# A change to a kernel

A Trainium2 kernel in Tile for eight cores. Each change is traced through the code before it is run; then its result is given, and at the end why.

## The inputs

From the reference program:

~~~python
kernel_name = 'mk_prb_d1_jaxref_r4_2f3741'
_drawn_inputs = setup_float32
def setup_float32(seed: int=0):
    np.random.seed(seed)
    _w = jnp.asarray
    def _L0_attn_setup():
        import jax, jax.numpy as jnp
        import numpy as np
        B, N, C, H = (8, 1024, 256, 16)
        D = C // H
        EPS = 1e-12
        def _l2norm(x):
            n = jnp.sqrt(jnp.sum(x * x, axis=-1, keepdims=True))
            return x / jnp.maximum(n, EPS)
        key = jax.random.key(0)
        ks = jax.random.split(key, 5)
        return {'x': jax.random.normal(ks[0], (B, N, C), dtype=jnp.float32), 'qkv_w': jax.random.normal(ks[1], (C, 3 * C), dtype=jnp.float32) * 0.02, 'qkv_b': jax.random.normal(ks[2], (3 * C,), dtype=jnp.float32) * 0.02, 'proj_w': jax.random.normal(ks[3], (C, C), dtype=jnp.float32) * 0.02, 'proj_b': jax.random.normal(ks[4], (C,), dtype=jnp.float32) * 0.02}
    _L0_attn_in = _L0_attn_setup()
    def _L0_ffn_setup():
        import jax, jax.numpy as jnp
        import numpy as np
        HIDDEN = 256
        INTER = 1024
        key = jax.random.key(0)
        k1, k2, k3, k4, k5 = jax.random.split(key, 5)
        hidden_states = jax.random.normal(k1, (4, 512, HIDDEN), dtype=jnp.float32)
        W1 = jax.random.normal(k2, (HIDDEN, INTER), dtype=jnp.float32) * (1.0 / np.sqrt(HIDDEN))
        b1 = jax.random.normal(k3, (INTER,), dtype=jnp.float32) * 0.02
        W2 = jax.random.normal(k4, (INTER, HIDDEN), dtype=jnp.float32) * (1.0 / np.sqrt(INTER))
        b2 = jax.random.normal(k5, (HIDDEN,), dtype=jnp.float32) * 0.02
        return {'hidden_states': hidden_states, 'W1': W1, 'b1': b1, 'W2': W2, 'b2': b2}
    _L0_ffn_in = _L0_ffn_setup()
    _d = {'L0_attn_x': _L0_attn_in['x'], 'L0_attn_qkv_w': _L0_attn_in['qkv_w'], 'L0_attn_qkv_b': _L0_attn_in['qkv_b'], 'L0_attn_proj_w': _L0_attn_in['proj_w'], 'L0_attn_proj_b': _L0_attn_in['proj_b'], 'L0_ffn_W1': _L0_ffn_in['W1'], 'L0_ffn_b1': _L0_ffn_in['b1'], 'L0_ffn_W2': _L0_ffn_in['W2'], 'L0_ffn_b2': _L0_ffn_in['b2']}
    _x0 = _d['L0_attn_x']
    _d['L0_attn_x'] = jax.random.normal(jax.random.fold_in(jax.random.key(0), 1), (8, 1024, 256), dtype=_x0.dtype)
    del _x0
    return _d
def setup_float32(seed=0):
    import zlib
    import numpy as np
    out = dict(_drawn_inputs(seed))
    spreads = {}
    factors = {'L0_attn_proj_b': 6.418, 'L0_ffn_b1': 8.0, 'L0_ffn_b2': 6.418}
    for name, (base, spread) in spreads.items():
        noise = np.random.default_rng([zlib.crc32(name.encode()), seed]).standard_normal(out[name].shape)
        drawn = base * np.exp(spread * noise) if base else spread * noise
        out[name] = jnp.asarray(drawn.astype(out[name].dtype))
    for name, factor in factors.items():
        out[name] = (out[name] * factor).astype(out[name].dtype)
    return out
def setup_inputs():
    return {k: jnp.asarray(v).astype(jnp.bfloat16) for k, v in setup_float32(0).items()}
~~~

## The kernel

This version passes the check below.

~~~python
import ml_dtypes
import numpy as np
import concourse.bass as bass
from concourse import mybir
from concourse.libnrt import PhysicalAddress, get_dma_mask_from_physical
from concourse.replica_groups import logical_to_physical_core_id
BF = mybir.dt.bfloat16
F32 = mybir.dt.float32
ACT = mybir.ActivationFunctionType
ALU = mybir.AluOpType
ET = mybir.EngineType
NT = 8
C = 256
GROUPS = ((0, 2), (2, 6), (6, 8))
CHUNKS = tuple((t, t + 1, t in (0, 5, 6, 7)) for t in range(NT))
ORDER = """
B1:O BN0:V AG0:V BN1:V SQ00:A RC00:V AG1:V NA00:V QB0:P:t KB0:P:q TR00:P:h SQ01:A RC01:V NA01:V
TR01:P:h TC00:A K00:P TC01:A K0:P BN3:V BN2:V AG3:V AG2:V SQ1:A BN5:V BN4:V RC1:V AG5:V KS0:A
KB1:P:q Q0:P AG4:V SQ2:A QA0:A QS0:O F00:P:k R00:A F01:P:h R01:A NA1:V NB1:V TR1:P:h F03:P:k
F04:P:t R03:A RC2:V NB2:V NA2:V TR2:P:k TC2:A TC1:V K1:P BN7:V BN6:V AG7:V AG6:V SQ3:A KR0:V
QB1:N:h Q1:P QA1:V F06:P:h R04:A RC3:V KS1:A KR1:V NB3:V NA3:V BS:O WV1:O X4:O KQ0:A KM0:O KI0:V
KH0:V F05:P:k R05:A R06:A F17:P:k F07:P:t WV0:O X0:O KQ1:A R07:A KM1:O X6:O X7:O KB2:P:h R17:A
K2:P KS2:A KB3:A:q F16:P:h TR3:P:k KI1:V TC3:V KR2:V QR0:V KH1:V F10:P:t R10:A KQ2:A KM2:O KI2:V
F14:P:k R14:A G0:P K3:P KS3:A KR3:V KH2:V X3:O R16:A QQ0:A QM0:O QI0:V KQ3:A F12:P:t F11:P:k
R11:A G1:P F15:P:q R15:A F21:P:k R21:A F13:P:h R13:A F02:P:k R02:A KM3:O KI3:V KH3:V G2:P G3:P
QS1:O QR1:V QQ1:A QB3:N:k QB2:N:h Q2:P QA2:V Q3:P QM1:V QI1:V GS:A KV:P:q R12:A YF1:P:h KVM:V
MP:P:t X5:O QS2:A QR2:V QQ2:A QA3:V X1:O QH0:O QT0:P:q YF0:P:h MC:A QC0:V YM1:P QM2:V QI2:V
YA1:V YM0:P YA0:V QS3:A QR3:V QH1:O QT1:P:q QC1:A YF2:P:t QH2:V YM2:P X2:O YA2:V YF3:P:k YM3:P
YA3:V QT2:P:t QC2:A YF4:P:k YM4:P F27:P:h YA4:V F26:P:q R26:V R27:A F22:P:h R22:A F23:P:t R23:V
QQ3:A QM3:V QI3:V QH3:V F25:P:k F24:P:k R25:A F20:P:h R20:A R24:A YF5:P:h YM5:P YA5:V QT3:P:t
QC3:A YF6:P:h YM6:P YA6:V YF70:P:q YM70:P YA70:V YF71:P:h YM71:P YA71:V
"""
def input_shard_spec():
    return {"L0_attn_x": (("core_a", "core_b", "hbm"), None, None)}
def kernel(tc, ins, outs):
    nc = tc.nc
    x = ins["L0_attn_x"]
    out = outs[0]
    xin = x[0, :, :].rearrange("(p t) c -> p t c", t=NT)
    outv = out[:, :, :].rearrange("b (p t) c -> p b t c", t=NT)
    qkv_w, qkv_b = ins["L0_attn_qkv_w"], ins["L0_attn_qkv_b"]
    wqkv_v = qkv_w[:, :].rearrange("(k p) c -> p k c", p=128)
    blk = np.kron(np.eye(8, dtype=np.float32), np.ones((16, 16), dtype=np.float32))
    mask_d = nc.inline_tensor(blk.astype(ml_dtypes.bfloat16), name="mask_tbl")
    with (
        tc.tile_pool(name="w", bufs=1) as wp,
        tc.tile_pool(name="act", bufs=1) as ap,
        tc.tile_pool(name="tmp", bufs=4) as tp,
        tc.tile_pool(name="ps2", bufs=2, space=bass.MemoryType.PSUM) as pp,
        tc.tile_pool(name="ps1", bufs=1, space=bass.MemoryType.PSUM) as pp1,
    ):
        every = ap.tile([128, 8, NT, C], BF, name="every")
        y = every[:, 0, :, :]
        with tc.collective(
            replica_groups=[list(range(8))], shared_outs=[every[:]], sems=sum(1 + s for *_, s in CHUNKS)
        ) as cc:
            xs = ap.tile([128, NT, C], BF, name="xs")
            wqk = wp.tile([128, 2, 512], BF, name="wqk")
            bqk = wp.tile([128, 512], BF, name="bqk")
            w1 = wp.tile([128, 2, 1024], BF, name="w1")
            b1 = wp.tile([128, 8], BF, name="b1")
            bpb = wp.tile([128, 2, 256], BF, name="bpb")
            wv0 = wp.tile([128, 2, 256], BF, name="wv0")
            wvl = wp.tile([128, 256], BF, name="wvl")
            mask = wp.tile([128, 128], BF, name="mask")
            w2 = wp.tile([128, 8, 256], BF, name="w2")
            wpj = wp.tile([128, 2, 256], BF, name="wpj")
            wv = wp.tile([128, 2, 256], BF, name="wv")
            wz = wp.tile([128, 512], BF, name="wz")
            ones = wp.tile([128, 128], BF, name="ones")
            eps = wp.tile([128, 1], F32, name="eps")
            zero = wp.tile([128, 1], F32, name="zero")
            warm_act = wp.tile([128, 1], F32, name="warm_act")
            ident = wp.tile([128, 128], BF, name="ident")
            b1f = wp.tile([128, 8], F32, name="b1f")
            bsum = wp.tile([128, 256], F32, name="bsum")
            xn = ap.tile([128, NT, C], BF, name="xn")
            xnT = ap.tile([128, 2, NT, 128], BF, name="xnT")
            qT = ap.tile([128, 2, NT, 128], BF, name="qT")
            hT = ap.tile([128, 8, NT, 128], BF, name="hT")
            xb = ap.tile([128, NT, C], F32, name="xb")
            M = wp.tile([128, 2, 256], BF, name="M")
            gt = pp1.tile([128, 2, 256], F32, name="gt")
            with tc.manual_schedule(engines={ET.PE, ET.Activation, ET.DVE, ET.Pool, ET.SP}):
                def bank(shape, dtype, tag):
                    pool = pp1 if tag == "t" else pp
                    return pool.tile(shape, dtype, name="ps_" + tag, tag=tag)
                def ld(dst, src):
                    nc.sync.dma_start(dst, src)
                def ldx(lo, hi):
                    ld(xs[:, lo:hi, :], xin[:, lo:hi, :])
                ldx(0, 1)
                ldx(1, 2)
                ld(bqk[:], qkv_b[0:512].unsqueeze(0).to_broadcast([128, 512]))
                ld(wqk[:], wqkv_v[:, :, 0:512])
                ldx(2, 4)
                w1_v = ins["L0_ffn_W1"][:, :].rearrange("(k p) c -> p k c", p=128)
                ldx(4, 6)
                ld(w1[:, :, 0:512], w1_v[:, :, 0:512])
                ld(w1[:, :, 512:1024], w1_v[:, :, 512:1024])
                ldx(6, 8)
                ld(
                    b1[:].rearrange("p (h k) -> p h k", h=2),
                    ins["L0_ffn_b1"][:].rearrange("(h p k) -> p h k", h=2, k=4),
                )
                ld(bpb[:, 0, :], ins["L0_attn_proj_b"][:].unsqueeze(0).to_broadcast([128, 256]))
                ld(bpb[:, 1, :], ins["L0_ffn_b2"][:].unsqueeze(0).to_broadcast([128, 256]))
                ld(wv0[:], wqkv_v[:, :, 512:768])
                ld(wvl[:], qkv_w[255:256, 512:768].to_broadcast([128, 256]))
                ld(wv[127:128, 1, :], qkv_b[512:768].unsqueeze(0))
                ld(
                    w2[:].rearrange("p (h k) c -> p h k c", h=2),
                    ins["L0_ffn_W2"][:, :].rearrange("(h p k) c -> p h k c", h=2, k=4),
                )
                ld(mask[:], mask_d[:, :])
                ld(wpj[:], ins["L0_attn_proj_w"][:, :].rearrange("(k p) c -> p k c", p=128))
                nc.vector.memset(wz[:], 0.0)
                nc.vector.memset(ones[:], 1.0 / 128.0)
                nc.vector.memset(eps[:], 1e-5)
                nc.vector.memset(zero[:], 0.0)
                nc.scalar.activation(warm_act[:], eps[:], ACT.Sqrt, bias=zero[:])
                nc.gpsimd.memset(ident[:], 1.0)
                nc.gpsimd.affine_select(
                    out=ident[:], in_=ident[:], compare_op=ALU.is_equal, fill=0.0, base=0,
                    pattern=[[-1, 128]], channel_multiplier=1,
                )
                for tag in "kkqqhh":
                    wps = bank([128, 512], F32, tag)
                    nc.tensor.matmul(wps[:], wz[:, 0:128], wz[:], start=True, stop=True)
                mv = [tp.tile([128, 2, 2], F32, name="mv") for _ in range(4)]
                rs = [tp.tile([128, 2], F32, name="rs") for _ in range(4)]
                nm = [tp.tile([128, 2], F32, name="nm") for _ in range(4)]
                sts, tps, kps, qps, qbs, sqk, sqq, kns, qns = ({} for _ in range(9))
                rks, rqs, hps, yps, misc = ({} for _ in range(5))
                q_bias = set()
                def copy(e, dst, src):
                    if e == "V":
                        nc.vector.tensor_copy(dst, src)
                    else:
                        nc.scalar.copy(dst, src)
                def heads(ap2):
                    return ap2.rearrange("p u (h d) -> p (u h) d", d=16)
                def per_head(r):
                    return r[:].unsqueeze(2).to_broadcast([128, 32, 16])
                def square(eng, out_t, in_t):
                    if eng == "A":
                        nc.scalar.activation(out_t, in_t, ACT.Square)
                    else:
                        eng = nc.vector if eng == "V" else nc.gpsimd
                        eng.tensor_tensor(out_t, in_t, in_t, op=ALU.mult)
                def op_BN(t, e):
                    sts[t] = tp.tile([128, 6], F32, name="st")
                    nc.vector.bn_stats(sts[t][:], xs[:, t, :])
                def op_AG(t, e):
                    nc.vector.bn_aggr(mv[t // 2][:, t % 2, :], sts[t][:])
                def norm_v(t, eng=nc.vector):
                    i, u = divmod(t, 2)
                    eng.tensor_scalar(
                        xn[:, t, :], xs[:, t, :], mv[i][:, u, 0:1], rs[i][:, u : u + 1],
                        op0=ALU.subtract, op1=ALU.mult,
                    )
                def op_SQ(i, e, u=slice(0, 2)):
                    nc.scalar.activation(rs[i][:, u], mv[i][:, u, 1], ACT.Sqrt, bias=eps[:])
                def op_RC(i, e, u=slice(0, 2)):
                    nc.vector.reciprocal(rs[i][:, u], rs[i][:, u])
                def op_NM(i, e):
                    nc.vector.scalar_tensor_tensor(
                        nm[i][:], mv[i][:, :, 0], -1.0, rs[i][:], op0=ALU.mult, op1=ALU.mult
                    )
                def op_NA(i, e):
                    norm_v(2 * i)
                def op_NB(i, e):
                    if e != "A":
                        norm_v(2 * i + 1, nc.vector if e == "V" else nc.gpsimd)
                    else:
                        nc.scalar.activation(
                            xn[:, 2 * i + 1, :], xs[:, 2 * i + 1, :], ACT.Identity,
                            bias=nm[i][:, 1:2], scale=rs[i][:, 1:2],
                        )
                def trans(key, src, ts, tag):
                    ps = tps[key] = bank([128, 2, 2, 128], BF, tag)
                    for u, t in enumerate(ts):
                        for k in range(2):
                            nc.tensor.transpose(
                                ps[:, k, u, :], src(t)[:, 128 * k : 128 * k + 128], ident[:]
                            )
                def op_TR(i, e, tag):
                    trans(("x", i), lambda t: xn[:, t, :], (2 * i, 2 * i + 1), tag)
                def op_TC(i, e):
                    copy(e, xnT[:, :, 2 * i : 2 * i + 2, :], tps["x", i][:])
                    nc.gpsimd.memset(xn[:, 2 * i : 2 * i + 2, 255:256], 1.0)
                def op_TR0(u, e, tag):
                    trans(("x0", u), lambda t: xn[:, t, :], (u,), tag)
                def op_TC0(u, e):
                    nc.scalar.copy(xnT[:, :, u, :], tps["x0", u][:, :, 0, :])
                    nc.gpsimd.memset(xn[:, u, 255:256], 1.0)
                def bias(ps, src, e):
                    b = src.unsqueeze(1).to_broadcast([128, 2, 256])
                    if e == "P":
                        nc.tensor.matmul(
                            ps[:], ones[:], b, start=True, stop=False, skip_group_check=True
                        )
                    else:
                        copy(e, ps[:], b)
                def op_KB(i, e, tag):
                    kps[i] = bank([128, 2, 256], F32, tag)
                    bias(kps[i], bqk[:, 256:512], e)
                def k_mm(i, u):
                    for j in range(2):
                        nc.tensor.matmul(
                            kps[i][:, u, :], xnT[:, j, 2 * i + u, :], wqk[:, j, 256:512],
                            start=False, stop=(j == 1), skip_group_check=True,
                        )
                def op_K(i, e):
                    for u in range(2):
                        k_mm(i, u)
                def op_QB(i, e, tag):
                    qps[i] = bank([128, 2, 256], F32, tag)
                    if e != "N":
                        bias(qps[i], bqk[:, 0:256], e)
                        q_bias.add(i)
                def op_Q(i, e):
                    for u in range(2):
                        for j in range(2):
                            nc.tensor.matmul(
                                qps[i][:, u, :], xnT[:, j, 2 * i + u, :], wqk[:, j, 0:256],
                                start=(j == 0 and i not in q_bias), stop=(j == 1),
                                skip_group_check=i in q_bias,
                            )
                def op_KS(i, e):
                    sqk[i] = tp.tile([128, 2, 256], BF, name="sqk")
                    square(e, sqk[i][:], kps[i][:])
                def reduce(r, sq):
                    nc.vector.tensor_reduce(
                        r[:], heads(sq[:]), axis=mybir.AxisListType.X, op=ALU.add
                    )
                def op_KR(i, e):
                    rks[i] = tp.tile([128, 32], F32, name="rk")
                    reduce(rks[i], sqk[i])
                def op_KQ(i, e):
                    nc.scalar.activation(rks[i][:], rks[i][:], ACT.Sqrt, bias=zero[:])
                def op_KM(i, e):
                    eng = nc.vector if e == "V" else nc.gpsimd
                    eng.tensor_scalar_max(rks[i][:], rks[i][:], 1e-12)
                def op_KI(i, e):
                    nc.vector.reciprocal(rks[i][:], rks[i][:])
                def op_KH(i, e):
                    kns[i] = tp.tile([128, 2, 256], BF, name="kn")
                    nc.vector.tensor_tensor(
                        heads(kns[i][:]), heads(kps[i][:]), per_head(rks[i]), op=ALU.mult
                    )
                def op_G(i, e):
                    for u in range(2):
                        t = 2 * i + u
                        for j in range(2):
                            nc.tensor.matmul(
                                gt[:, j, :], xn[:, t, 128 * j : 128 * j + 128], kns[i][:, u, :],
                                start=(t == 0 and j == 0), stop=(t == NT - 1),
                                skip_group_check=True,
                            )
                def op_QA(i, e):
                    qbs[i] = tp.tile([128, 2, 256], BF, name="qb")
                    if i in q_bias:
                        copy(e, qbs[i][:], qps[i][:])
                        return
                    nc.vector.tensor_tensor(
                        qbs[i][:], qps[i][:], bqk[:, 0:256].unsqueeze(1).to_broadcast([128, 2, 256]),
                        op=ALU.add,
                    )
                def op_QS(i, e):
                    sqq[i] = tp.tile([128, 2, 256], BF, name="sqq")
                    square(e, sqq[i][:], qbs[i][:])
                def op_QR(i, e):
                    rqs[i] = tp.tile([128, 32], F32, name="rq")
                    reduce(rqs[i], sqq[i])
                def op_QQ(i, e):
                    nc.scalar.activation(rqs[i][:], rqs[i][:], ACT.Sqrt, bias=zero[:])
                def op_QM(i, e):
                    eng = nc.vector if e == "V" else nc.gpsimd
                    eng.tensor_scalar_max(rqs[i][:], rqs[i][:], 1e-12)
                def op_QI(i, e):
                    nc.vector.reciprocal(rqs[i][:], rqs[i][:])
                def op_QH(i, e):
                    qns[i] = tp.tile([128, 2, 256], BF, name="qn")
                    eng = nc.vector if e == "V" else nc.gpsimd
                    eng.tensor_tensor(
                        heads(qns[i][:]), heads(qbs[i][:]), per_head(rqs[i]), op=ALU.mult
                    )
                def op_QT(i, e, tag):
                    trans(("q", i), lambda u: qns[i][:, u, :], (0, 1), tag)
                def op_QC(i, e):
                    copy(e, qT[:, :, 2 * i : 2 * i + 2, :], tps["q", i][:])
                def op_F(n, e, tag):
                    g, k = divmod(n, 10)
                    lo, hi = GROUPS[g]
                    h = hps[n] = bank([128, 4, 128], F32, tag)
                    for j in range(2):
                        nc.tensor.matmul(
                            h[:, 0 : hi - lo, :].rearrange("p a b -> p (a b)"),
                            w1[:, j, 512 * (k // 4) + k % 4 : 512 * (k // 4) + 512 : 4],
                            xnT[:, j, lo:hi, :].rearrange("p a b -> p (a b)"),
                            start=j == 0, stop=j == 1,
                        )
                def op_R(n, e):
                    g, k = divmod(n, 10)
                    lo, hi = GROUPS[g]
                    if e == "V":
                        nc.vector.tensor_scalar(
                            hT[:, k, lo:hi, :], hps[n][:, 0 : hi - lo, :], b1f[:, k : k + 1], 0.0,
                            op0=ALU.add, op1=ALU.max,
                        )
                    else:
                        nc.scalar.activation(
                            hT[:, k, lo:hi, :], hps[n][:, 0 : hi - lo, :], ACT.Relu,
                            bias=b1f[:, k : k + 1],
                        )
                def op_B(_, e):
                    nc.gpsimd.tensor_copy(b1f[:], b1[:])
                def op_BS(_, e):
                    nc.gpsimd.tensor_tensor(bsum[:], bpb[:, 0, :], bpb[:, 1, :], op=ALU.add)
                def op_WV(j, e):
                    n = 128 - j
                    nc.gpsimd.tensor_tensor(wv[:n, j, :], wv0[:n, j, :], wvl[:n], op=ALU.subtract)
                def op_X(t, e):
                    nc.gpsimd.tensor_tensor(xb[:, t, :], xs[:, t, :], bsum[:], op=ALU.add)
                def op_GS(_, e):
                    gs = misc["gs"] = wp.tile([128, 2, 256], BF, name="gs")
                    copy(e, gs[:], gt[:])
                def op_KV(_, e, tag):
                    kvp = misc["kvp"] = bank([128, 2, 128], F32, tag)
                    gs = misc["gs"]
                    for a in range(2):
                        for j in range(2):
                            nc.tensor.matmul(
                                kvp[:, a, :], wv[:, j, 128 * a : 128 * a + 128],
                                gs[:, j, 128 * a : 128 * a + 128], start=j == 0, stop=j == 1,
                            )
                def op_KVM(_, e):
                    kvs = misc["kvs"] = wp.tile([128, 2, 128], BF, name="kvs")
                    nc.vector.tensor_tensor(
                        kvs[:], misc["kvp"][:], mask[:].unsqueeze(1).to_broadcast([128, 2, 128]),
                        op=ALU.mult,
                    )
                def op_MP(_, e, tag):
                    mp = misc["mp"] = bank([128, 2, 256], F32, tag)
                    for a in range(2):
                        nc.tensor.matmul(
                            mp[:, a, :], misc["kvs"][:, a, :], wpj[:, a, :], start=True, stop=True
                        )
                def op_MC(_, e):
                    copy(e, M[:], misc["mp"][:])
                def cols(n):
                    return (n, slice(0, 256)) if n < 8 else (7, slice(128 * (n - 70), 128 * (n - 69)))
                def op_YF(n, e, tag):
                    t, cs = cols(n)
                    yp = yps[n] = bank([128, cs.stop - cs.start], F32, tag)
                    for k in range(8):
                        nc.tensor.matmul(
                            yp[:], hT[:, k, t, :], w2[:, k, cs], start=k == 0, stop=False
                        )
                def op_YM(n, e):
                    t, cs = cols(n)
                    for a in range(2):
                        nc.tensor.matmul(
                            yps[n][:], qT[:, a, t, :], M[:, a, cs], start=False, stop=a == 1
                        )
                def op_YA(n, e):
                    t, cs = cols(n)
                    nc.vector.tensor_tensor(y[:, t, cs], yps[n][:], xb[:, t, cs], op=ALU.add)
                fns = {
                    "BN": op_BN, "AG": op_AG, "SQ": op_SQ, "RC": op_RC, "NM": op_NM, "NA": op_NA,
                    "NB": op_NB, "TR": op_TR, "TC": op_TC, "KB": op_KB, "K": op_K, "Q": op_Q, "QB": op_QB,
                    "KS": op_KS, "KR": op_KR, "KQ": op_KQ, "KM": op_KM, "KI": op_KI, "KH": op_KH,
                    "G": op_G, "QA": op_QA, "QS": op_QS, "QR": op_QR, "QQ": op_QQ, "QM": op_QM,
                    "QI": op_QI, "QH": op_QH, "QT": op_QT, "QC": op_QC, "F": op_F, "R": op_R,
                    "B": op_B, "BS": op_BS, "WV": op_WV, "X": op_X, "GS": op_GS, "KV": op_KV,
                    "KVM": op_KVM, "MP": op_MP, "MC": op_MC, "YF": op_YF, "YM": op_YM,
                    "YA": op_YA,
                }
                single = {
                    "SQ": lambda u, e: op_SQ(0, e, slice(u, u + 1)),
                    "RC": lambda u, e: op_RC(0, e, slice(u, u + 1)),
                    "NA": lambda u, e: norm_v(u),
                    "TR": op_TR0, "TC": op_TC0,
                }
                for item in ORDER.split():
                    name, e, *tag = item.split(":")
                    kind = name.rstrip("0123456789")
                    idx = name[len(kind) :]
                    if kind == "K" and idx in ("00", "0"):
                        k_mm(0, 0 if idx == "00" else 1)
                    elif kind in single and len(idx) == 2:
                        single[kind](int(idx[1]), e, *tag)
                    else:
                        fns[kind](int(idx or 0), e, *tag)
            for arm in tc.SwitchCoreId([ET.Pool, ET.SP], n=128):
                rank = arm.logical % 8
                root = logical_to_physical_core_id(arm.logical - rank, arm.node_id_4, trn_type="TRN2")
                pa = PhysicalAddress.from_phys(root)
                sems = iter(cc.sems)
                if rank:
                    half = rank // 4
                    mask_e = get_dma_mask_from_physical(arm.pa.phys, root)
                    for lo, hi, split in CHUNKS:
                        sem = [next(sems) for _ in range(1 + split)][half * split]
                        cc.remote_dma(
                            every[:, rank, lo:hi, :], y[:, lo:hi, :],
                            remote_sem=sem, pid=pa.pnc,
                            routing_id=pa.rid, dma_engine_mask=mask_e,
                        )
                    continue
                cc.wait_entry_barrier(synchronizes=[every[:, 1, :, :]])
                inc = [0, 0]
                for r in range(1, 8):
                    src = logical_to_physical_core_id(
                        arm.logical + r, arm.node_id_4, trn_type="TRN2"
                    )
                    inc[r // 4] += get_dma_mask_from_physical(src, root).bit_count()
                for lo, hi, split in CHUNKS:
                    if hi == NT:
                        parts = ((0, 1, 0), (1, 4, inc[0]), (4, 8, inc[1]))
                    elif split:
                        parts = ((0, 4, inc[0]), (4, 8, inc[1]))
                    else:
                        parts = ((0, 8, sum(inc)),)
                    for r0, r1, n in parts:
                        if n:
                            cc.wait_inc(
                                next(sems), n,
                                acquire=[every[:, max(r0, 1) : r1, lo:hi, :]],
                            )
                        nc.sync.dma_start(
                            outv[:, r0:r1, lo:hi, :], every[:, r0:r1, lo:hi, :]
                        )
~~~

## The check

Each version is built for the chip and then run in the instruction-level simulator with its race detector on. The run must end, and the outputs must be finite and agree with the reference within bounds. A version can fail by a data race, a semaphore race, a deadlock, NaN or inf, wrong values, a read of memory that it has not written, or a refusal by the build. The simulator fills memory that was never written with NaN and refuses most reads of bytes that still belong to an earlier tile. Tile gives a tile its slot at its first write; tiles of one tag take their slots in the order in which the code first writes them, while other ready work may be reordered; a deadlock over slots is found when the kernel is built.

## Change 1, to the kernel above

~~~diff
--- before.py
+++ after.py
@@ -14,21 +14,21 @@
 GROUPS = ((0, 2), (2, 6), (6, 8))
 CHUNKS = tuple((t, t + 1, t in (0, 5, 6, 7)) for t in range(NT))
 ORDER = """
-B1:O BN0:V AG0:V BN1:V SQ00:A RC00:V AG1:V NA00:V QB0:P:t KB0:P:q TR00:P:h SQ01:A RC01:V NA01:V
-TR01:P:h TC00:A K00:P TC01:A K0:P BN3:V BN2:V AG3:V AG2:V SQ1:A BN5:V BN4:V RC1:V AG5:V KS0:A
-KB1:P:q Q0:P AG4:V SQ2:A QA0:A QS0:O F00:P:k R00:A F01:P:h R01:A NA1:V NB1:V TR1:P:h F03:P:k
-F04:P:t R03:A RC2:V NB2:V NA2:V TR2:P:k TC2:A TC1:V K1:P BN7:V BN6:V AG7:V AG6:V SQ3:A KR0:V
-QB1:N:h Q1:P QA1:V F06:P:h R04:A RC3:V KS1:A KR1:V NB3:V NA3:V BS:O WV1:O X4:O KQ0:A KM0:O KI0:V
-KH0:V F05:P:k R05:A R06:A F17:P:k F07:P:t WV0:O X0:O KQ1:A R07:A KM1:O X6:O X7:O KB2:P:h R17:A
-K2:P KS2:A KB3:A:q F16:P:h TR3:P:k KI1:V TC3:V KR2:V QR0:V KH1:V F10:P:t R10:A KQ2:A KM2:O KI2:V
-F14:P:k R14:A G0:P K3:P KS3:A KR3:V KH2:V X3:O R16:A QQ0:A QM0:O QI0:V KQ3:A F12:P:t F11:P:k
-R11:A G1:P F15:P:q R15:A F21:P:k R21:A F13:P:h R13:A F02:P:k R02:A KM3:O KI3:V KH3:V G2:P G3:P
-QS1:O QR1:V QQ1:A QB3:N:k QB2:N:h Q2:P QA2:V Q3:P QM1:V QI1:V GS:A KV:P:q R12:A YF1:P:h KVM:V
-MP:P:t X5:O QS2:A QR2:V QQ2:A QA3:V X1:O QH0:O QT0:P:q YF0:P:h MC:A QC0:V YM1:P QM2:V QI2:V
-YA1:V YM0:P YA0:V QS3:A QR3:V QH1:O QT1:P:q QC1:A YF2:P:t QH2:V YM2:P X2:O YA2:V YF3:P:k YM3:P
-YA3:V QT2:P:t QC2:A YF4:P:k YM4:P F27:P:h YA4:V F26:P:q R26:V R27:A F22:P:h R22:A F23:P:t R23:V
-QQ3:A QM3:V QI3:V QH3:V F25:P:k F24:P:k R25:A F20:P:h R20:A R24:A YF5:P:h YM5:P YA5:V QT3:P:t
-QC3:A YF6:P:h YM6:P YA6:V YF70:P:q YM70:P YA70:V YF71:P:h YM71:P YA71:V
+B1:O QB0:P:q BN0:V KB0:P:t BN1:V AG0:V SQ00:A AG1:V RC00:V SQ01:A RC01:V NA00:V TR00:P:k TC00:A
+NA01:V TR01:P:q TC01:A BN3:V BN2:V AG3:V AG2:V BN4:V BN5:V SQ1:A RC1:V K00:P K0:P KS0:A AG4:V
+AG5:V SQ2:A BS:O Q0:P QA0:A F01:P:h R01:A F00:P:k R00:A F05:P:k R05:A NA1:V NB1:V TR1:P:h
+F04:P:q KB1:P:q RC2:V NA2:V NB2:V TR2:P:h TC2:A TC1:V K1:P KR0:V BN7:V BN6:V AG7:V F03:P:k KQ0:A
+R03:A F06:P:k AG6:V SQ3:A F02:P:h R02:A KS1:A R04:V F11:P:h R11:A R06:A F13:P:k R13:A KB2:P:q
+K2:P KS2:A KM0:V KI0:V RC3:V KH0:V F07:P:t G0:P QS0:O X2:O X7:O NA3:V NB3:O TR3:P:h TC3:A KR1:V
+KQ1:A F14:P:h F15:P:k R14:A R07:V KB3:V:k QR0:V KR2:V KQ2:A X1:O WV1:O X3:O KM1:O KI1:V KH1:V
+X0:O KM2:O KI2:V F10:P:h K3:P KS3:A QQ0:A R15:A KR3:V KQ3:A F12:P:t F17:P:h R10:A R17:A R12:A
+G1:P F16:P:q R16:A KH2:V KM3:V KI3:V X6:O QM0:O WV0:O QI0:V X4:O QH0:O QB1:N:k QB3:N:q Q1:P
+QB2:N:q KH3:V QA1:V X5:O Q3:P G2:P G3:P QS1:V QA3:V QR1:V F23:P:h F26:P:k Q2:P GS:A KV:P:t KVM:V
+QQ1:A QM1:O QA2:V QI1:V QT0:P:k YF1:P:h QS2:V QC0:V QS3:A QR3:V MP:P:t MC:A R26:A R23:A YF0:P:q
+YM0:P YA0:V QH1:O QT1:P:t QC1:A YM1:P YA1:V QR2:V QQ3:A QM3:V QQ2:A QM2:V YF2:P:h YM2:P YA2:V
+YF3:P:k F22:P:q QI2:V QH2:V YM3:P YA3:V F27:P:k R27:A F21:P:q R22:V QT2:P:h QC2:V YF4:P:k YM4:P
+F20:P:h YA4:V QI3:V QH3:V F25:P:k R25:V R20:A R21:A F24:P:q R24:A YF5:P:t YM5:P YA5:V QT3:P:q
+QC3:A YF6:P:q YM6:P YA6:V YF71:P:k YM71:P YA71:V YF70:P:q YM70:P YA70:V
 """
 def input_shard_spec():
     return {"L0_attn_x": (("core_a", "core_b", "hbm"), None, None)}
~~~

### Trace

1. Inventory. The diff has one hunk, the `ORDER` string.
   - Operations move within the five manually scheduled queues (PE, Activation, DVE, Pool, SP).
   - PSUM tags change, for example `QB0:P:q`, `KB0:P:t`, `TR00:P:k`, `TR01:P:q`, `KB1:P:q`, `KB2:P:q`, `KB3:V:k`, `QB1:N:k`, `QT1:P:t` and `YF5:P:t`.
   - Engines change: `NB3:O`, `KB3:V`, `KM0:V`, `R04:V`, `R07:V`, `QS1:V`, `QS2:V`, `QC0:V` and `QH2:V`, among others.
   - Shapes, the collective, its semaphores, the loads and the op functions do not change.

2. Is every operation still present once?
   - F group 0: 01, 00, 05, 04, 03, 06, 02, 07. Group 1: 11, 13, 14, 15, 10, 12, 17, 16. Group 2: 23, 26, 22, 27, 21, 20, 25, 24. That is eight each, and each F has one R.
   - X0 to X7, BN and AG 0 to 7, and both WV halves appear. Each i has its K, Q and G stages.
   - YF, YM and YA cover 0 to 6, 70 and 71.
   - Nothing is dropped.

3. First normalisation chain. AG0 precedes SQ00, and AG1 precedes SQ01. RC00 precedes NA00, then TR00 and TC00. RC01 precedes NA01, then TR01 and TC01. K00 and K0 come after both copies and after KB0. SQ1 follows AG3 and AG2, SQ2 follows AG4 and AG5, and SQ3 follows AG7 and AG6. The `st` tag has four slots: BN4 and BN5 reuse those of BN0 and BN1, whose AG ops precede them. BN7 and BN6 come after AG3 and AG2. This closes.

4. `xnT` and the ones column. The first group-1 F is F11, and TC2 and TC1 stand before it. The first group-2 F is F23, after TC3. `op_TC` issues `nc.gpsimd.memset(xn[:, 2 * i : 2 * i + 2, 255:256], 1.0)` after the transposes, and every G(i) follows its TC. For i = 3, `NB3:O` writes `xn[:, 7, :]`, TR3 reads it, and TC3 then sets the column. The tracked write, read and write order is kept.

5. Tag `t`, one slot. The sequence is KB0, F07, F12, KV, MP, QT1, YF5.
   - KB0's last reader is KH0, directly before F07.
   - R07 precedes F12, and R12 precedes KV. KVM precedes MP, MC precedes QT1, and QC1 precedes YF5.
   - KH0 needs KI0, KM0, KQ0, KR0 and KS0. All stand earlier, and none needs a PE instruction after F07.
   - No cycle.

6. Tag `q`, two slots.
   - QB0 is read last by QA0, and TR01 by TC01, both before F04 and KB1.
   - KB2 follows R04, so F04's slot is free while KB1 lives until KH1.
   - F16 comes after KH1. KB2 ends at KH2 and F16 at R16, before Q3 and Q2 make the first writes of QB3 and QB2. Tile creation order and first-write order agree: 3, then 2.
   - YF0 follows QA3 and QA2. F22 has a free slot, and F21 comes after YA0. F24 comes after R22, QT3 after R21, YF6 after R24, and YF70 after QC3.
   - Never more than two live.

7. Tag `h`: F01, TR1, TR2, F02, F11, TR3, F14, F10, F17, F23, YF1, YF2, QT2, F20. The releases needed, from TR2 onward, are R01, TC1, TC2, R02, R11, TC3, R14, R10, R17, R23, YA1 and YA2. Each is written before the allocation that needs it. Closes.

8. Tag `k`: TR00, F00, F05, F03, F06, F13, F15, KB3, QB1, F26, QT0, YF3, F27, YF4, F25, YF71.
   - R06 and R13 precede F15.
   - KB3 lives from its seed to KH3, and F15 from its matmuls to R15.
   - Q1 makes QB1's first write after R15. F26 comes after KH3, and QT0 after QA1. YF3 comes after R26, F27 after QC0, YF4 after YA3, F25 after R27, and YF71 after YA4.
   - No slot wait points forward in the order.

9. `KB3:V:k` runs `copy(e, ps[:], b)`, a DVE write into PSUM. K3 then accumulates with `start=False`. The Trainium skill, PSUM page, states that DVE writes leave `has_written` alone, so the seed is added to only where an earlier matmul left the bit set. Which tile used the bank before?
   - F15 is still live at KB3 (its reader R15 comes later), so KB3 takes the other `k` slot.
   - With oldest-free rotation, counting the two warm-ups, the slots are: TR00 0, F00 1, F05 0, F03 1, F06 0, F13 1, F15 0, KB3 1. KB3 follows F13.
   - F13 is group 1, `lo, hi = 2, 6`: four tiles of 128, hence all 512 columns. Its start matmul clears the bank and sets every column.
   - K3 therefore adds to the bias in both halves.

10. Could KB3 follow F06 instead? F06 has `lo, hi = 0, 2` and writes 256 columns; its start clears the other 256 bits. The second half of K3 would then overwrite its bias, and tile 7 would lose the k bias with finite results.
    - That needs F06 and F13 in different slots and F15 taking F13's slot although F06's was freed earlier: R06 stands before R13 on Activation, whose queue is FIFO.
    - If reuse always picks the latest-freed slot in program order, TR00 to F15 all share one slot. KB3 then meets the warm-up bank, also written over 512 columns.
    - Counted in program order, only a mixed choice fails. The printed lines do not fix the choice, so a small risk remains.

11. The other K seeds use `e == "P"`: KB0, KB1 and KB2 start with a bias matmul of `start=True` over 512 columns, as QB0 does. QB1, QB2 and QB3 use `N`, with a start at j = 0 of each half. The second half's start clears bits, not the finished first half. G runs 0, 1, 2, 3, so its only start stays first in `gt`.

12. Engine legality.
    - NB3 on Pool is a `tensor_scalar` with SBUF input, output and [128, 1] fp32 scalars. No PSUM is involved.
    - QM and KM on Pool use SBUF only.
    - R04 and R07 on DVE read one PSUM tensor and write bf16 to SBUF.
    - KB3 writes fp32 to PSUM, which satisfies the four-byte rule.
    - QS1 and QS2 on DVE read one SBUF tensor twice, so both inputs start in the same quadrant.

13. Late data.
    - QR0 follows QS0, QQ0 follows QR0, QM0 and QI0 precede QH0, and QT0 follows.
    - Pair 1: QA1, QS1, QR1, QQ1, QM1, QI1, QH1, QT1. Pair 2: QA2, QS2, QR2, QQ2, QM2, QI2, QH2, QT2. Pair 3: QA3, QS3, QR3, QQ3, QM3, QI3, QH3, QT3.
    - YM0 and YM1 follow QC0 and MC, YM2 and YM3 QC1, YM4 and YM5 QC2, and YM6, YM71 and YM70 QC3.
    - KV follows WV0, WV1 and GS. BS precedes the first X, and X(t) precedes YA(t).
    - YF6 and YF7x come after R24, the last group-2 R.

14. Deadlock over engines. Each read stands after its producer and each slot reuse after its last reader, so the written order is itself a valid execution order. Pool waits such as KM1 on KQ1, QS0 on QA0 and NB3 on RC3 all point backward. The collective reads `y` after YA as before; swapping YA71 and YA70 leaves both halves of chunk 7 as producers.

15. Weighing. No race, cycle, missing operand or illegal operand follows from the printed lines. The riskiest new access is K3 accumulating on the DVE seed of KB3. F13's full 512-column write closes it under oldest-free rotation. A residual chance of lost bias, which would show as wrong values, depends on slot choice. The forecast is a pass.

Verdict before the run: it passes the check (chance of passing: 84 in 100).

### Result

The version passed the check.

## Why change 1 passed

A near version read memory that it had not written, or went out of bounds:

~~~text
concourse.bass_interp.WorkerFailure: Worker process crashed during simulation: 1 (exit code 1), 2 (exit code 1), 3 (exit code 1), 4 (exit code 1), 5 (exit code 1), 6 (exit code 1), 7 (exit code 1), 8 (exit code 1)
Worker 1 raised RuntimeError: Attempt to read data for sbuf tensor xnT_134 (id: 28) accessed memory that's partially uninitialized
(The other workers' errors are in this exception's `raised`, and on stderr.)
~~~

From that version to this one:

~~~diff
--- before.py
+++ after.py
@@ -12,24 +12,22 @@
 NT = 8
 C = 256
-GROUPS = ((0, 2), (2, 5), (5, 7), (7, 8))
+GROUPS = ((0, 2), (2, 6), (6, 8))
 CHUNKS = tuple((t, t + 1, t in (0, 5, 6, 7)) for t in range(NT))
 ORDER = """
-KB0:P:k BN0:V AG0:V SQ00:A BN1:V AG1:V SQ01:A RC00:V NA00:V QB0:P:h TR00:P:q TC00:A RC01:V
-NA01:V TR01:P:t TC01:A BN3:V BN2:V AG3:V AG2:V SQ1:A BN5:V BN4:V KB2:P:k K00:P K0:P KS0:A RC1:V
-AG5:V AG4:V SQ2:A Q0:P QA0:A B1:O F01:P:h R01:A NB1:V NA1:V TR1:P:q F07:P:q R07:A KR0:V RC2:V
-F02:P:t R02:A F00:P:h R00:A KQ0:A F06:P:h R06:A TC1:V F14:P:q F10:P:q BN6:V BN7:V AG6:V AG7:V
-SQ3:A NA2:V R10:V R14:A BS:O NB2:O RC3:V KM0:O KI0:V X5:O QB1:N:t Q1:P QA1:V NB3:O NA3:V KH0:V
-TR2:P:h TC2:A KB1:P:h K1:P KS1:A KR1:V F16:P:q R16:A K2:P KS2:A F05:P:q R05:A TR3:P:t TC3:V
-KR2:V QS0:O QR0:V KQ1:A KB3:A:k KM1:O KI1:V KH1:V F13:P:q R13:A G0:P F04:P:q F12:P:h X4:O WV1:O
-KQ2:A KM2:O X3:O X1:O X2:O X0:O WV0:O KI2:V R04:A K3:P KS3:A KR3:V KH2:V F17:P:q F21:P:t R21:A
-R12:A KQ3:A KM3:V QQ0:A QM0:V KI3:V QI0:V QH0:O KH3:V R17:A F03:P:q F15:P:h G1:P QB2:N:h Q2:P
-QA2:V QS1:A QR1:V QS2:V G2:P R15:A R03:A F35:P:q R35:A QB3:N:k F23:P:t Q3:P G3:P GS:A R23:A
-YF0:P:h QQ1:A QR2:V KV:P:q KVM:V X6:O QM1:O QT0:P:k QC0:A F24:P:h X7:O QA3:V QI1:V QH1:O QQ2:A
-QM2:V QI2:V QH2:O F11:P:t R11:V MP:P:q YF1:P:q MC:A YM1:P YA1:V YM0:P YA0:V QT1:P:k QC1:A R24:A
-QS3:V QR3:V QQ3:A YF2:P:t YM2:P YA2:V YF3:P:h YM3:P F20:P:h F30:P:k R20:A R30:A QM3:V YA3:V
-F27:P:q R27:A QI3:V QH3:V F26:P:t R26:V F22:P:k QT2:P:h F33:P:k F25:P:q R33:V R22:V YF4:P:q
-QC2:A YM4:P YA4:V F31:P:h R31:V R25:A YF5:P:k YM5:P YA5:V F37:P:q R37:A F32:P:t R32:A F34:P:k
-F36:P:q R36:A R34:A QT3:P:h QC3:V YF6:P:h YM6:P YA6:V YF71:P:k YM71:P YA71:V YF70:P:k YM70:P
-YA70:V
+B1:O QB0:P:q BN0:V KB0:P:t BN1:V AG0:V SQ00:A AG1:V RC00:V SQ01:A RC01:V NA00:V TR00:P:k TC00:A
+NA01:V TR01:P:q TC01:A BN3:V BN2:V AG3:V AG2:V BN4:V BN5:V SQ1:A RC1:V K00:P K0:P KS0:A AG4:V
+AG5:V SQ2:A BS:O Q0:P QA0:A F01:P:h R01:A F00:P:k R00:A F05:P:k R05:A NA1:V NB1:V TR1:P:h
+F04:P:q KB1:P:q RC2:V NA2:V NB2:V TR2:P:h TC2:A TC1:V K1:P KR0:V BN7:V BN6:V AG7:V F03:P:k KQ0:A
+R03:A F06:P:k AG6:V SQ3:A F02:P:h R02:A KS1:A R04:V F11:P:h R11:A R06:A F13:P:k R13:A KB2:P:q
+K2:P KS2:A KM0:V KI0:V RC3:V KH0:V F07:P:t G0:P QS0:O X2:O X7:O NA3:V NB3:O TR3:P:h TC3:A KR1:V
+KQ1:A F14:P:h F15:P:k R14:A R07:V KB3:V:k QR0:V KR2:V KQ2:A X1:O WV1:O X3:O KM1:O KI1:V KH1:V
+X0:O KM2:O KI2:V F10:P:h K3:P KS3:A QQ0:A R15:A KR3:V KQ3:A F12:P:t F17:P:h R10:A R17:A R12:A
+G1:P F16:P:q R16:A KH2:V KM3:V KI3:V X6:O QM0:O WV0:O QI0:V X4:O QH0:O QB1:N:k QB3:N:q Q1:P
+QB2:N:q KH3:V QA1:V X5:O Q3:P G2:P G3:P QS1:V QA3:V QR1:V F23:P:h F26:P:k Q2:P GS:A KV:P:t KVM:V
+QQ1:A QM1:O QA2:V QI1:V QT0:P:k YF1:P:h QS2:V QC0:V QS3:A QR3:V MP:P:t MC:A R26:A R23:A YF0:P:q
+YM0:P YA0:V QH1:O QT1:P:t QC1:A YM1:P YA1:V QR2:V QQ3:A QM3:V QQ2:A QM2:V YF2:P:h YM2:P YA2:V
+YF3:P:k F22:P:q QI2:V QH2:V YM3:P YA3:V F27:P:k R27:A F21:P:q R22:V QT2:P:h QC2:V YF4:P:k YM4:P
+F20:P:h YA4:V QI3:V QH3:V F25:P:k R25:V R20:A R21:A F24:P:q R24:A YF5:P:t YM5:P YA5:V QT3:P:q
+QC3:A YF6:P:q YM6:P YA6:V YF71:P:k YM71:P YA71:V YF70:P:q YM70:P YA70:V
 """
 def input_shard_spec():
~~~

The near version broke at the span each F reads from `xnT`. `op_F` takes `xnT[:, j, lo:hi, :]`, while `op_TC` writes only `xnT[:, :, 2 * i : 2 * i + 2, :]`. A group-1 F with `(2, 6)` reads tiles 2 to 5, so both TC1 and TC2 must be written before it.

This version has `TR2:P:h TC2:A TC1:V` ahead of its first group-1 item, `F11:P:h`. Group 2, `(6, 8)`, starts at `F23:P:h`, after `TC3:A`.

The near version had `(2, 5)`, so its group 1 read tiles 2, 3 and 4. Its order ran `TC1:V F14:P:q F10:P:q` and reached `TR2:P:h TC2:A` only later. Tiles 2 and 3 were written; tile 4 was not. That fits "partially uninitialized" on `xnT_134`. The message names no reader, but on PE both F14 and F10 stand ahead of the TR2 that feeds TC2, and F14 is the first of them.

The rule comes from the check: a version can fail by a read of memory that it has not written. A read traced before its producer has no write to depend on, so Tile adds no wait on that producer. The remaining slot reuses close in `ORDER`: every release stands before the allocation that needs it. With the DVE-seeded KB3 the outputs were also within bounds.

The trace in hindsight. The forecast was right, and step 4 holds the condition that the near version broke: TC2 and TC1 before F11, TC3 before F23.

Step 1 is false in three items. "PSUM tags change, for example … `KB1:P:q`": KB1 already had tag q. "Engines change: … `QC0:V` and `QH2:V`": both were already on V. No later step rests on these.

Steps 9 and 10 rested on a guess about which free slot Tile takes; in step 10, the warm-up bank in the latest-freed case is part of that guess. The pass shows outputs within bounds. It prints neither the slot chosen nor whether a k bias lost on tile 7 alone would leave the bounds, as step 15 assumes, and it settles nothing about the chip. The build, which finds deadlocks over slots, found none, as steps 5 to 8 said.

To carry over. When a hand-written order moves matmuls that read a range of tiles, expand each group's `lo:hi` and check that every copy filling part of that range stands earlier in the order, including the tile at its upper edge.
